# A change to a kernel

A Trainium2 kernel in Tile. Each change is traced through the code before it is run; then its result is given, and at the end why.

## The reference

~~~python
import numpy as np
import jax
import jax.numpy as jnp
def _softmax(x, axis=-1):
    return jax.nn.softmax(x, axis=axis)
def _gelu(x):
    return jax.nn.gelu(x, approximate=True)
def _silu(x):
    return jax.nn.silu(x)
def _sigmoid(x):
    return jax.nn.sigmoid(x)
def _layernorm(x, axis=-1, eps=1e-05):
    m = jnp.mean(x, axis=axis, keepdims=True)
    v = jnp.var(x, axis=axis, keepdims=True)
    return (x - m) / jnp.sqrt(v + eps)
def _scatter_add(tgt, idx, src, axis=0):
    return tgt.at[idx].add(src)
def _segment_sum(src, seg, n):
    return jax.ops.segment_sum(src, seg, n)
kernel_name = 'mk_seq_postln_d1_jaxref_r4_1a40e1'
def setup_inputs(seed: int=0):
    np.random.seed(seed)
    _w = jnp.asarray
    def _L0_attn_setup():
        import jax, jax.numpy as jnp
        import numpy as np
        import math
        B, N, E, D = (4, 2048, 256, 64)
        key = jax.random.key(seed)
        kx, kq, kk, kv, ko = jax.random.split(key, 5)
        x = jax.random.normal(kx, (B, N, E), dtype=jnp.float32)
        wq = jnp.sign(jax.random.normal(kq, (D, E), dtype=jnp.float32)) / math.sqrt(E)
        wk = jnp.sign(jax.random.normal(kk, (D, E), dtype=jnp.float32)) / math.sqrt(E)
        wv = jnp.sign(jax.random.normal(kv, (D, E), dtype=jnp.float32)) / math.sqrt(E)
        wo = jnp.sign(jax.random.normal(ko, (E, D), dtype=jnp.float32)) / math.sqrt(D)
        return {'x': x, 'wq': wq, 'wk': wk, 'wv': wv, 'wo': wo}
    _L0_attn_in = _L0_attn_setup()
    def _L0_ffn_setup():
        import jax, jax.numpy as jnp
        import numpy as np
        D_IN, D_HID = (256, 1024)
        def _ternary(key, shape):
            return jax.random.randint(key, shape, -1, 2).astype(jnp.float32)
        def _tlin(x, w, s):
            return jnp.einsum('bsi,oi->bso', x, w) * s
        key = jax.random.key(seed)
        ks = jax.random.split(key, 12)
        inv = lambda fan: 1.0 / np.sqrt(fan).astype(np.float32)
        return {'x': jax.random.normal(ks[0], (4, 512, D_IN), dtype=jnp.float32), 'w1_w': _ternary(ks[1], (D_HID, D_IN)), 'w1_s': jax.random.uniform(ks[2], (D_HID,), dtype=jnp.float32) * inv(D_IN), 'w2_w': _ternary(ks[3], (D_HID, D_IN)), 'w2_s': jax.random.uniform(ks[4], (D_HID,), dtype=jnp.float32) * inv(D_IN), 'h1_w': _ternary(ks[5], (D_HID, D_HID)), 'h1_s': jax.random.uniform(ks[6], (D_HID,), dtype=jnp.float32) * inv(D_HID), 'h2_w': _ternary(ks[7], (D_HID, D_HID)), 'h2_s': jax.random.uniform(ks[8], (D_HID,), dtype=jnp.float32) * inv(D_HID), 'w3_w': _ternary(ks[9], (D_IN, D_HID)), 'w3_s': jax.random.uniform(ks[10], (D_IN,), dtype=jnp.float32) * inv(D_HID)}
    _L0_ffn_in = _L0_ffn_setup()
    _d = {'L0_attn_x': _L0_attn_in['x'], 'L0_attn_wq': _L0_attn_in['wq'], 'L0_attn_wk': _L0_attn_in['wk'], 'L0_attn_wv': _L0_attn_in['wv'], 'L0_attn_wo': _L0_attn_in['wo'], 'L0_ffn_w1_w': _L0_ffn_in['w1_w'], 'L0_ffn_w1_s': _L0_ffn_in['w1_s'], 'L0_ffn_w2_w': _L0_ffn_in['w2_w'], 'L0_ffn_w2_s': _L0_ffn_in['w2_s'], 'L0_ffn_h1_w': _L0_ffn_in['h1_w'], 'L0_ffn_h1_s': _L0_ffn_in['h1_s'], 'L0_ffn_h2_w': _L0_ffn_in['h2_w'], 'L0_ffn_h2_s': _L0_ffn_in['h2_s'], 'L0_ffn_w3_w': _L0_ffn_in['w3_w'], 'L0_ffn_w3_s': _L0_ffn_in['w3_s']}
    _x0 = _d['L0_attn_x']
    _d['L0_attn_x'] = jax.random.normal(jax.random.fold_in(jax.random.key(seed), 1), (1, 4096, 256), dtype=_x0.dtype)
    del _x0
    return _d
def reference(L0_attn_x, L0_attn_wq, L0_attn_wk, L0_attn_wv, L0_attn_wo, L0_ffn_w1_w, L0_ffn_w1_s, L0_ffn_w2_w, L0_ffn_w2_s, L0_ffn_h1_w, L0_ffn_h1_s, L0_ffn_h2_w, L0_ffn_h2_s, L0_ffn_w3_w, L0_ffn_w3_s):
    def _L0_attn_ref(x, wq, wk, wv, wo):
        import jax, jax.numpy as jnp
        import numpy as np
        import math
        B, N, E, D = (4, 2048, 256, 64)
        Q = jnp.einsum('bne,de->bnd', x, wq)
        K = jnp.einsum('bne,de->bnd', x, wk)
        V = jnp.einsum('bne,de->bnd', x, wv)
        energy = jnp.einsum('bnd,bne->bde', K, V)
        context = jnp.einsum('bnd,bde->bne', Q, energy)
        context = context * jnp.asarray(math.sqrt(3.0 / D), dtype=context.dtype)
        out = jnp.einsum('bnd,ed->bne', context, wo)
        return out
    def _L0_ffn_ref(x, w1_w, w1_s, w2_w, w2_s, h1_w, h1_s, h2_w, h2_s, w3_w, w3_s):
        import jax, jax.numpy as jnp
        import numpy as np
        D_IN, D_HID = (256, 1024)
        def _ternary(key, shape):
            return jax.random.randint(key, shape, -1, 2).astype(jnp.float32)
        def _tlin(x, w, s):
            return jnp.einsum('bsi,oi->bso', x, w) * s
        h = jax.nn.silu(_tlin(x, w1_w, w1_s)) * _tlin(x, w2_w, w2_s)
        h = jax.nn.gelu(_tlin(h, h1_w, h1_s), approximate=False)
        h = jax.nn.gelu(_tlin(h, h2_w, h2_s), approximate=False)
        return _tlin(h, w3_w, w3_s)
    x = L0_attn_x
    x = _layernorm(x + _L0_attn_ref(x, L0_attn_wq, L0_attn_wk, L0_attn_wv, L0_attn_wo), axis=-1)
    x = _layernorm(x + _L0_ffn_ref(x, L0_ffn_w1_w, L0_ffn_w1_s, L0_ffn_w2_w, L0_ffn_w2_s, L0_ffn_h1_w, L0_ffn_h1_s, L0_ffn_h2_w, L0_ffn_h2_s, L0_ffn_w3_w, L0_ffn_w3_s), axis=-1)
    return x
_drawn_inputs = setup_inputs
def setup_inputs(seed=0):
    import zlib
    import numpy as np
    out = dict(_drawn_inputs(seed))
    spreads = {}
    factors = {'L0_ffn_w1_w': 8.0,
     'L0_ffn_w1_s': 8.0,
     'L0_ffn_w2_w': 8.0,
     'L0_ffn_w2_s': 8.0,
     'L0_ffn_h1_w': 8.0,
     'L0_ffn_h1_s': 8.0,
     'L0_ffn_h2_w': 8.0,
     'L0_ffn_h2_s': 8.0,
     'L0_ffn_w3_w': 8.0,
     'L0_ffn_w3_s': 8.0}
    for name, (base, spread) in spreads.items():
        noise = np.random.default_rng([zlib.crc32(name.encode()), seed]).standard_normal(out[name].shape)
        drawn = base * np.exp(spread * noise) if base else spread * noise
        out[name] = jnp.asarray(drawn.astype(out[name].dtype))
    for name, factor in factors.items():
        out[name] = (out[name] * factor).astype(out[name].dtype)
    return out
~~~

## The kernel

This version passes the check below. Parts that the changes do not touch are left out, as marked.

~~~python
import functools
import math
from collections import deque
from contextlib import ExitStack
import concourse.bass as bass
import concourse.tile as tile
from concourse import mybir
from concourse.masks import make_identity
from concourse._compat import with_exitstack
F32 = mybir.dt.float32
FR = mybir.dt.float32r
BF = mybir.dt.bfloat16
# ... lines 13 to 15 left out
AX = mybir.AxisListType
PSUM = bass.MemoryType.PSUM
DRAM = bass.MemoryType.DRAM
P = 128
B = 32
NTOK = 4096
E = 256
D = 64
H = 1024
T = 512
NT = NTOK // T
NP = NT // 2
NS = T // P
KE = E // P
KH = H // P
HK = KH // 2
# ... lines 32 to 37 left out
def block_kernel(ctx: ExitStack, tc: tile.TileContext, a: dict, out: bass.AP):
# ... lines 39 to 42 left out
    s1 = const("s1", [P, KH])
    s2 = const("s2", [P, KH])
    hs1 = const("hs1", [P, KH])
    hs2 = const("hs2", [P, KH])
    s3 = const("s3", [P, E])
    ident = const("ident", [P, P])
    mhalf = const("mhalf", [P, NS])
    once = const("once", [P, 1])
    m2hi = const("m2hi", [P, E], FR)
    m2lo = const("m2lo", [P, E], FR)
    flag = const("flag", [1, 1], I32)
    def rstd_of(pool, mv, tag, n=NS):
        r = pool.tile([P, NS], F32, tag=f"r{tag}", name=f"r{tag}")
        nc.vector.tensor_scalar(r[:, :n], mv[:, :n, 1], EPS, None, ALU.add)
        nc.gpsimd.tensor_tensor(r[:, :n], r[:, :n], mhalf[:, :n], ALU.pow)
        return r
    fast = ExitStack()
    fast.enter_context(tc.manual_schedule())
    dp = fast.enter_context(tc.tile_pool(name="dram", bufs=1, space=DRAM))
    bp = fast.enter_context(tc.tile_pool(name="banks", bufs=1, space=PSUM))
    wp = fast.enter_context(tc.tile_pool(name="weights", bufs=1))
    p1 = fast.enter_context(tc.tile_pool(name="one", bufs=1))
    p2 = fast.enter_context(tc.tile_pool(name="two", bufs=2))
    p3 = fast.enter_context(tc.tile_pool(name="three", bufs=3))
    bank = [bp.tile([P, T], F32, tag=f"bank{i}", name=f"bank{i}") for i in range(8)]
    al = [bank[i] for i in (6, 7, 4, 5)]
    be = [bank[i] for i in (0, 1, 2, 3)]
    ring = [(bank[4], bank[5]), (bank[0], bank[1]), (bank[2], bank[3])]
    aux = [bank[6], bank[7]]
    def weight(name, shape):
        return wp.tile(shape, FR, tag=name, name=name)
    w1 = weight("w1", [P, KE, H])
# ... lines 75 to 81 stand in the diff
    sw = [
        dp.tile([7, 2, P, HK, T // 2], F32, tag=f"sw{i}", name=f"sw{i}") for i in range(2)
    ]
    x2 = {}
    def load_x(t):
        x = p2.tile([P, NS, E], F32, tag="x", name=f"x{t}")
        for g in range(NS // 2):
            c = slice(2 * g, 2 * g + 2)
            nc.sync.dma_start(out=x[:, c, :], in_=a["x"][t][:, c, :])
        return x
    def attention_out(t):
        ps = []
        for g in range(NS // 2):
            po = aux[g].rearrange("p (j e) -> p j e", j=2)
            for j in range(2):
                q = stk[t][:, (2 * g + j) * P : (2 * g + j + 1) * P]
                nc.tensor.matmul(po[:, j, :], q, m2hi, start=True, stop=False)
                nc.tensor.matmul(po[:, j, :], q, m2lo, start=False, stop=True)
            ps.append(po)
        return ps
    def norm_stats(us, mv, s0):
        st = p2.tile([P, 2, 6], F32, tag="bn", name="bn")
        for j, u in enumerate(us):
            nc.vector.bn_stats(st[:, j, :], u)
        for j in range(len(us)):
            nc.vector.bn_aggr(mv[:, s0 + j, :], st[:, j, :])
    def attend_norm(t, x, ps, pool):
        mv = p2.tile([P, NS, 2], F32, tag="mv1", name=f"mv1_{t}")
        y = pool.tile([P, NS, E], F32, tag=f"x2_{t // 2 % 2}", name=f"x2_{t}", bufs=2)
        r = {}
        x2[t] = y
        def add(g, j=slice(0, 2)):
            u = x[:, 2 * g : 2 * g + 2, :][:, j, :]
            nc.vector.tensor_tensor(u, u, ps[g][:, j, :], ALU.add)
        def stats(g):
# ... lines 117 to 124 stand in the diff
        return add, stats, root, norm
    def turn_on_pe(t, slot):
        hi, lo = slot
        j = t % 2
        def turn(s0, s1):
            for k in range(KE):
                for s in range(s0, s1):
                    nc.tensor.transpose(
                        aux[k][:, s * P : (s + 1) * P], x2[t][:, s, k * P : (k + 1) * P], ident
                    )
        def split(s0, s1):
            c = slice(s0 * P, s1 * P)
            for k in range(KE):
                h = hi[:, 2 * j + k, c]
                nc.scalar.copy(h, aux[k][:, c])
                nc.vector.tensor_tensor(
                    lo[:, 2 * j + k, c], aux[k][:, c], h.bitcast(F32), ALU.subtract
                )
        return turn, split
    def move_blocks(t, x, k):
        c = xT[:, t % 2, k, :].rearrange("p (s t) -> p s t", s=NS)
        n = P // B
        for i in range(n):
            for q in range(n):
                nc.sync.dma_start(
                    out=c[i * B : (i + 1) * B, :, q * B : (q + 1) * B],
                    in_=x[q * B : (q + 1) * B, :, k * P + i * B : k * P + (i + 1) * B],
                )
    taken = [1]
    def next_slot():
        s = ops[taken[0] % 3]
        taken[0] += 1
        return s
    def convert(src):
        hi, lo = next_slot()
        for h in range(2):
            c = slice(2 * h, 2 * h + 2)
            nc.scalar.copy(hi[:, c, :], src[:, c, :])
            nc.vector.tensor_tensor(
# ... lines 164 to 169 stand in the diff
    HELD = 5
    def fetch():
        while wanted and len(held) < HELD:
            layer, m, h = wanted.popleft()
            w = p1.tile([P, HK, T // 2], FR, tag="ws", name=f"ws{m}", bufs=HELD)
            nc.sync.dma_start(out=w.bitcast(F32), in_=sw[layer][m, h])
            held.append(w)
    def product(ps, part, start):
        for h in range(2):
            w = held.popleft()
            for o in range(2):
                for k in range(HK):
                    for i in range(2):
                        nc.tensor.matmul(
                            ps[2 * h + o], w[:, k, o * P : (o + 1) * P], part[i][:, k, :],
                            start=start and k == 0 and i == 0, stop=k == HK - 1 and i == 1,
                            skip_group_check=True,
                        )
        fetch()
# ... lines 189 to 255 stand in the diff
    att = ExitStack()
    q1 = att.enter_context(tc.tile_pool(name="att1", bufs=1))
    q2 = att.enter_context(tc.tile_pool(name="att2", bufs=2))
    wkv = q1.tile([P, KE, P], F32, tag="wkv", name="wkv")
    wo = q1.tile([D, E], F32, tag="wo", name="wo")
    es = q1.tile([D, 2, D], F32, tag="es", name="es")
    warm = q1.tile([P, T], BF, tag="warm", name="warm")
    nc.vector.memset(warm, 0.0)
    nc.scalar.dma_start(out=wkv, in_=a["wkv"])
    xt = [fb[t // 2][:, 2 * (t % 2) : 2 * (t % 2) + 2, :] for t in range(NT)]
    last = {}
# ... lines 267 to 273 stand in the diff
    nc.scalar.dma_start(out=wo, in_=a["wo"])
    for name, dst, t in (("wq", wq, 4), ("w1", w1, NT - 1)):
        tc.add_manual_dep(
            nc.gpsimd.dma_start(out=dst, in_=a[name]).ins, last[t].ins.name,
            mybir.DependencyInfo(mybir.DependencyClass.Sync, mybir.DependencyReason.DATA),
# ... lines 279 to 284 stand in the diff
    def copies(layer):
        w = a[f"h{layer + 1}"]
        for m, k0, o0 in ((A11, 0, 0), (A12, HK, 0), (A22, HK, T)):
            for h in range(2):
                c = slice(o0 + h * T // 2, o0 + (h + 1) * T // 2)
                nc.gpsimd.dma_start(out=sw[layer][m, h], in_=w[:, k0 : k0 + HK, c])
    def raw_blocks(layer, k, raw):
        w = a[f"h{layer + 1}"]
        for j in range(2):
            nc.sync.dma_start(
                out=raw[:, 2 * j : 2 * j + 2, :].rearrange("p b o -> p (b o)"),
                in_=w[:, k + j * HK, :],
            )
    def sums(layer, k, raw):
        a11, a21, a12, a22 = (raw[:, i, :] for i in range(4))
        so = [
            p1.tile([P, 2, T], FR, tag="so", name=f"so{layer}", bufs=2) for _ in range(2)
# ... lines 302 to 322 stand in the diff
    pw = acc()
    for _ in range(WARM):
        nc.tensor.matmul(pw, warm[:, :P], warm, start=True, stop=True)
    pe = aux[0][:, :D]
    xh, xl, kv, pq = {}, {}, {}, {}
    def keys_values(t):
        x = xt[t]
        hi, lo = ops[t % 6 // 2]
        c = slice(2 * (t % 2), 2 * (t % 2) + 2)
        xh[t], xl[t] = hi[:, c, :], lo[:, c, :]
        pk = acc().rearrange("p (s c) -> p s c", s=NS)
        for s in range(NS):
            for k in range(KE):
                nc.tensor.matmul(
                    pk[:, s, :], x[:, k, s * P : (s + 1) * P], wkv[:, k, :],
                    start=(k == 0), stop=(k == KE - 1),
                )
        kv[t] = q2.tile([P, NS, P], F32, tag="kv", name=f"kv{t}")
        nc.scalar.copy(xh[t], x)
        nc.scalar.copy(kv[t], pk)
        nc.vector.tensor_tensor(xl[t], x, xh[t].bitcast(F32), ALU.subtract)
    def energy(t):
        for s in range(NS):
            nc.tensor.matmul(
                pe[:D], kv[t][:, s, :D], kv[t][:, s, D:P],
                start=(t == 0 and s == 0), stop=(t == NT - 1 and s == NS - 1),
            )
    def queries(t, ks=range(KE)):
        if t not in pq:
            pq[t] = acc()
        for k in ks:
            for i, part in enumerate((xh[t], xl[t])):
                nc.tensor.matmul(
                    pq[t], wq[:, k, :], part[:, k, :],
                    start=(k == 0 and i == 0), stop=(k == KE - 1 and i == 1),
                )
    qf = {}
    def stack(t):
        nc.scalar.copy(stk[t], pq[t])
        if t < DIRECT:
            nc.vector.tensor_tensor(
                stk[t][D:P], pq[t][D:P], stk[t][D:P].bitcast(F32), ALU.subtract
            )
        else:
            qf[t] = q1.tile([P, T], F32, tag="qf", name=f"qf{t}")
            nc.scalar.copy(qf[t][D:P], pq[t][D:P])
    def stack_lo(t):
        nc.gpsimd.tensor_tensor(
            stk[t][D:P], qf[t][D:P], stk[t][D:P].bitcast(F32), ALU.subtract
        )
    EARLY = 2
    DIRECT = 3
    LATE = 6
    for t in range(NT):
        keys_values(t)
        if t > 0:
            energy(t - 1)
# ... lines 380 to 385 stand in the diff
        nc.scalar.mul(es[:, j, :], pe[:D, :], CSCALE)
    queries(2, (1,))
    pm = aux[1][:, :E]
    nc.tensor.matmul(pm, es.rearrange("e c d -> e (c d)"), wo, start=True, stop=True)
    nc.scalar.copy(m2hi, pm)
    nc.vector.tensor_tensor(m2lo, pm, m2hi.bitcast(F32), ALU.subtract)
    stack(2)
    queries(3)
    stack(3)
    stack_lo(3)
    po = attention_out(0)
    for t in range(4, NT):
        queries(t)
        if t < LATE:
            stack(t)
    add, stats, root, norm = attend_norm(0, xs[0], po, p2)
    for j in range(2):
        add(0, j)
    stats(0)
    root(0)
    stack_lo(4)
    for j in range(2):
        add(1, j)
    norm(0)
    norm(1)
    stats(1)
    root(1)
    stack_lo(5)
    slot = next_slot()
    turn, split = turn_on_pe(0, slot)
    turn(0, 2)
    split(0, 2)
    for t in range(LATE, NT):
        stack(t)
        stack_lo(t)
    norm(2)
    norm(3)
    def gate_products(ps, w, o, slot, j, c=slice(0, T)):
        for k in range(KE):
            for i, part in enumerate(slot):
                nc.tensor.matmul(
                    ps[:, c], w[:, k, o * P : (o + 1) * P], part[:, 2 * j + k, c],
                    start=(k == 0 and i == 0), stop=(k == KE - 1 and i == 1),
                )
    def gate(i, xb):
        j, o = divmod(i, KH)
        pa, pb = ring[i % 3]
        g = xb[2 * (o // HK) + j][:, o % HK]
        nc.scalar.activation(g, pa, AF.Silu, scale=s1[:, o : o + 1])
        nc.vector.scalar_tensor_tensor(g, pb, s2[:, o : o + 1], g, ALU.mult, ALU.mult)
    xb = (fb[0], fb[1], fb[2], fb[3], fb[4], fb[5])
    for o in range(3):
        for ps, w in zip(ring[o], (w1, w2)):
            gate_products(ps, w, o, slot, 0, slice(0, T // 2))
        if o == 1:
            turn(2, 4)
            split(2, 4)
    for o in range(3):
        for ps, w in zip(ring[o], (w1, w2)):
            gate_products(ps, w, o, slot, 0, slice(T // 2, T))
    att.close()
    late = fast.enter_context(tc.tile_pool(name="late", bufs=2))
    po = attention_out(1)
# ... lines 449 to 464 stand in the diff
    gate(2, xb)
    turn, split = turn_on_pe(1, slot)
    for i in range(3, 2 * KH):
        for ps, w in zip(ring[i % 3], (w1, w2)):
            gate_products(ps, w, i % KH, slot, i // KH)
        gate(i, xb)
# ... lines 471 to 535 stand in the diff
            ps = (al, be)[i // 2]
            part = slots[i]() if callable(slots[i]) else slots[i]
            k0 = (0, HK, HK, 0)[i]
            for s in range(NS):
                for k in range(HK):
                    for q in range(2):
                        nc.tensor.matmul(
                            ps[s][:, :E], part[q][:, k, s * P : (s + 1) * P],
                            w3[:, k0 + k, :],
                            start=i % 2 == 0 and k == 0 and q == 0,
                            stop=i % 2 == 1 and k == HK - 1 and q == 1,
# ... lines 547 to 558 stand in the diff
        def root(ss):
            norm_stats([y[:, s, :] for s in ss], mvo[:, t * NS : (t + 1) * NS, :], ss[0])
            rs = rstd_of(
# ... lines 562 to 569 stand in the diff
        def store(s0, s1):
            nc.sync.dma_start(out=out[t][:, s0:s1, :], in_=y[:, s0:s1, :])
# ... lines 572 to 600 stand in the diff
            first = []
            for i in range(2 * KH):
                for ps, w in zip(ring[i % 3], (w1, w2)):
                    gate_products(ps, w, i % KH, slot, i // KH)
                if i == 0:
                    take(tb - 2, 0)
                    take(tb - 2, 1)
                if i == 1:
                    take(tb - 2, 2)
# ... lines 610 to 616 stand in the diff
                    t = ta + 2 + int(i == 11)
                    steps[t] = attend_norm(
                        t, xs[t], attention_out(t), (p2, late)[(p + 1) % 2]
# ... lines 620 to 648 stand in the diff
        if p + 1 < NP:
            nc.scalar.activation(once, mhalf[:, :1], AF.Silu)
        made = {}
        def between(i, p=p, tail=tail, xb=xb):
            if i == 0:
                tail()
                made[2] = convert(xb[3])
            if i == 1:
                made[3] = convert(xb[1])
            if i == 2:
# ... lines 659 to 665 stand in the diff
        slot = made.get(4)
        xb = (xb[4], xb[5], xb[0], xb[2], xb[3], xb[1])
        if p + 1 < NP:
# ... lines 669 to 679 stand in the diff
            store(s - 1, s)
    ext = p1.tile([P, 3], F32, tag="ext", name="ext")
    nc.vector.tensor_reduce(ext[:, 0:1], differ, AX.X, ALU.add)
    nc.vector.tensor_reduce(ext[:, 1:2], mvo[:, :, 1], AX.X, ALU.max)
    nc.vector.tensor_reduce(ext[:, 2:3], mvo[:, :, 1], AX.X, ALU.min)
    norm(NS - 1)
    store(NS - 1, NS)
    px = bank[7][:1, : 3 * P].rearrange("p (i q) -> p i q", i=3)
    for i in range(3):
        nc.tensor.transpose(px[:, i, :], ext[:, i : i + 1], ident)
    one = p1.tile([1, 3], F32, tag="onep", name="onep")
    nc.vector.tensor_reduce(one[:, 0:2], px[:, 0:2, :], AX.X, ALU.max)
    nc.vector.tensor_reduce(one[:, 2:3], px[:, 2, :], AX.X, ALU.min)
    nc.vector.scalar_tensor_tensor(
        one[:, 1:2], one[:, 1:2], SPREAD, one[:, 2:3], ALU.mult, ALU.is_le
    )
    nc.vector.scalar_tensor_tensor(
        one[:, 0:1], one[:, 0:1], 1.0, one[:, 1:2], ALU.min, ALU.is_lt
    )
    nc.vector.tensor_scalar(flag, one[:, 0:1], -1.0, 1.0, ALU.mult, ALU.add)
    differs = nc.values_load(
        flag, min_val=0, max_val=1,
        skip_runtime_bounds_check_because="0 or 1: a comparison's result, taken from 1",
    )
    fast.close()
    with tc.If(differs > 0):
        general(tc, a, out, locals())
def general(tc, a, out, c):
    nc = tc.nc
    rstd_of = c["rstd_of"]
    with (
        tc.tile_pool(name="gw", bufs=1) as wp,
        tc.tile_pool(name="gp", bufs=2) as p2,
        tc.tile_pool(name="gacc", bufs=6, space=PSUM) as acc,
        tc.tile_pool(name="gaux", bufs=2, space=PSUM) as aux,
    ):
        def weight(name):
            w = wp.tile(list(a[name].shape), F32, tag=f"g{name}", name=f"g{name}")
            nc.sync.dma_start(out=w, in_=a[name])
            return w
        wq, w1, w2, h1, h2, w3 = (weight(n) for n in ("wq", "w1", "w2", "h1", "h2", "w3"))
        m2 = wp.tile([P, E], F32, tag="gm2", name="gm2")
        nc.vector.tensor_tensor(
            m2, c["m2hi"].bitcast(F32), c["m2lo"].bitcast(F32), ALU.add
        )
        def layer_norm(dst, u):
            mv = p2.tile([P, 1, 2], F32, tag="gmv", name="gmv")
            st = p2.tile([P, 6], F32, tag="gbn", name="gbn")
            nc.vector.bn_stats(st, u)
            nc.vector.bn_aggr(mv[:, 0, :], st)
            r = rstd_of(p2, mv, "g", 1)
            nc.vector.tensor_scalar(
                dst, u, mv[:, 0, 0:1], r[:, 0:1], ALU.subtract, ALU.mult
            )
        def products(w, o, src, nk):
            ps = acc.tile([P, T], F32, tag="acc", name="gps")
            for k in range(nk):
                nc.tensor.matmul(
                    ps, w[:, k, o * P : (o + 1) * P], src[:, k, :],
# ... lines 739 to 741 left out
        def gelu_layer(src, w, sc):
            h = p2.tile([P, KH, T], F32, tag="gh", name="gh")
            for o in range(KH):
                ps = products(w, o, src, KH)
                nc.scalar.activation(h[:, o, :], ps, AF.Gelu, scale=sc[:, o : o + 1])
            return h
        for t in range(NT):
            xt = p2.tile([P, KE, T], F32, tag="gxt", name="gxt")
            x = p2.tile([P, NS, E], F32, tag="gx", name="gx", bufs=1)
            nc.sync.dma_start(out=xt, in_=a["xt"][t])
            nc.sync.dma_start(out=x, in_=a["x"][t])
            q = p2.tile([D, T], F32, tag="gq", name="gq", bufs=1)
            pq = products(wq, 0, xt, KE)
            nc.scalar.copy(q, pq[:D])
            xT = p2.tile([P, KE, T], F32, tag="gxT", name="gxT", bufs=1)
            for s in range(NS):
# ... lines 758 to 761 left out
                nc.vector.tensor_tensor(x[:, s, :], x[:, s, :], po, ALU.add)
                layer_norm(x[:, s, :], x[:, s, :])
                for k in range(KE):
                    pt = aux.tile([P, P], F32, tag="aux", name="gpt")
                    nc.tensor.transpose(pt, x[:, s, k * P : (k + 1) * P], c["ident"])
                    nc.vector.tensor_copy(xT[:, k, s * P : (s + 1) * P], pt)
            h = p2.tile([P, KH, T], F32, tag="gh", name="gh")
            for o in range(KH):
                pa = products(w1, o, xT, KE)
                pb = products(w2, o, xT, KE)
                g = p2.tile([P, T], F32, tag="gg", name="gg")
                nc.scalar.activation(g, pa, AF.Silu, scale=c["s1"][:, o : o + 1])
                nc.vector.scalar_tensor_tensor(
                    h[:, o, :], pb, c["s2"][:, o : o + 1], g, ALU.mult, ALU.mult
                )
            h = gelu_layer(h, h1, c["hs1"])
            h = gelu_layer(h, h2, c["hs2"])
            y = p2.tile([P, NS, E], F32, tag="gy", name="gy", bufs=1)
            for s in range(NS):
                ps = acc.tile([P, E], F32, tag="acc", name="gpy")
                for k in range(KH):
                    nc.tensor.matmul(
                        ps, h[:, k, s * P : (s + 1) * P], w3[:, k, :],
                        start=(k == 0), stop=(k == KH - 1),
                    )
                nc.vector.tensor_tensor(y[:, s, :], ps, c["s3"], ALU.mult)
                nc.vector.tensor_tensor(y[:, s, :], y[:, s, :], x[:, s, :], ALU.add)
                layer_norm(y[:, s, :], y[:, s, :])
            nc.sync.dma_start(out=out[t], in_=y)
def _chunks(w):
    o, i = w.shape
    return w.T.reshape(i // P, P, o).transpose(1, 0, 2)
def kernel(**inputs):
# ... lines 795 to 797 left out
    v = {k.split("_", 1)[1]: np.asarray(x) for k, x in inputs.items()}
    x = v["attn_x"].reshape(NTOK, E)
    wq, wk, wv, wo = (v[f"attn_w{c}"] for c in "qkvo")
    arrays = {
        "x": x.reshape(NT, NS, P, E).transpose(0, 2, 1, 3),
        "xt": x.T.reshape(KE, P, NT, T).transpose(2, 1, 0, 3),
        "wq": _chunks(np.concatenate([wq, wq], axis=0)),
        "wkv": _chunks(np.concatenate([wv, wk], axis=0)),
        "wo": wo.T,
# ... lines 807 to 809 left out
        "h2": _chunks(v["ffn_h2_w"]),
        "w3": _chunks(v["ffn_w3_w"]),
        "s1": v["ffn_w1_s"].reshape(KH, P).T,
        "s2": v["ffn_w2_s"].reshape(KH, P).T,
        "hs1": v["ffn_h1_s"].reshape(KH, P).T,
        "hs2": v["ffn_h2_s"].reshape(KH, P).T,
# ... lines 816 to 825 left out
    out = nc.dram_tensor("out", (NT, P, NS, E), F32, kind="ExternalOutput").ap()
# ... lines 827 to 829 left out
    got = r.results[0]["out"]
    return got.transpose(0, 2, 1, 3).reshape(1, NTOK, E)
~~~

## The check

Each version is built for the chip and then run in the instruction-level simulator with its race detector on. The run must end, and the outputs must be finite and agree with the reference within bounds. A version can fail by a data race, a semaphore race, a deadlock, NaN or inf, wrong values, a read of memory that it has not written, or a refusal by the build. The simulator fills memory that was never written with NaN and refuses most reads of bytes that still belong to an earlier tile. Tile gives a tile its slot at its first write; tiles of one tag take their slots in the order in which the code first writes them, while other ready work may be reordered; a deadlock over slots is found when the kernel is built.

## Change 1, to the kernel above

~~~diff
--- before.py
+++ after.py
@@ -75,7 +75,8 @@
     w2 = weight("w2", [P, KE, H])
     w3 = weight("w3", [P, KH, E])
     wq = weight("wq", [P, KE, P])
-    stk = [weight(f"stk{t}", [P, T]) for t in range(NT)]
+    stacks = weight("stk", [P, NT, T])
+    stk = [stacks[:, t, :] for t in range(NT)]
     fb = [wp.tile([P, HK, T], F32, tag=f"f{i}", name=f"f{i}") for i in range(6)]
     ops = [(weight(f"hi{i}", [P, HK, T]), weight(f"lo{i}", [P, HK, T])) for i in range(3)]
     xT = wp.tile([P, 2, KE, T], F32, tag="xT", name="xT")
@@ -117,8 +118,8 @@
             norm_stats([x[:, 2 * g + j, :] for j in range(2)], mv, 2 * g)
         def root(g):
             r[g] = rstd_of(p2, mv[:, 2 * g : 2 * g + 2, :], "a", 2)
-        def norm(s):
-            nc.vector.tensor_scalar(
+        def norm(s, engine=nc.vector):
+            engine.tensor_scalar(
                 y[:, s, :], x[:, s, :], mv[:, s, 0:1],
                 r[s // 2][:, s % 2 : s % 2 + 1], ALU.subtract, ALU.mult,
             )
@@ -164,6 +165,7 @@
                 lo[:, c, :], src[:, c, :], hi[:, c, :].bitcast(F32), ALU.subtract
             )
         return hi, lo
+    FILL = {2: 2.0, 3: 4.0, 4: 1.5, 5: 3.5}
     ORDER = [A11, A12, S2, S1, S3, A22, S4]
     wanted = deque((layer, m, h) for _ in range(NP) for layer in range(2) for m in ORDER for h in range(2))
     held = deque()
@@ -189,67 +191,71 @@
     def plus(dst, u, v, op=ALU.add, engine=nc.vector):
         engine.tensor_tensor(dst, u, v, op)
     background = deque()
-    def fill(n):
-        for _ in range(n):
-            if background:
-                background.popleft()()
+    owed = [0.0]
+    def fill(us):
+        owed[0] += us
+        while background and owed[0] > 0:
+            cost, job = background.popleft()
+            owed[0] -= cost
+            job()
+        if not background:
+            owed[0] = 0.0
     def square_layer(xb, first, sc, tail):
         ba, bb, bc, bd, b5, b6 = xb
         def gelu(dst, src, o):
             nc.scalar.activation(dst, src, AF.Gelu, scale=sc[:, o : o + 1])
-        product(al, first[0], True)
-        tail()
-        for h in range(2):
+        def both(h):
             c = slice(2 * h, 2 * h + 2)
             plus(ba[:, c], bb[:, c], ba[:, c], ALU.subtract)
             plus(b5[:, c], bd[:, c], ba[:, c], ALU.subtract)
-        t2 = convert(b5)
-        for k in range(HK):
-            plus(bc[:, k], bc[:, k], b5[:, k], ALU.subtract, nc.gpsimd)
-        for k in range(HK):
-            plus(bb[:, k], bd[:, k], bb[:, k], ALU.subtract, nc.gpsimd)
-        product(be, first[1], True)
-        t1 = convert(ba)
-        fill(1)
         def c11(o):
             plus(b6[:, o], b6[:, o], be[o])
             gelu(b6[:, o], b6[:, o], o)
-        for o in range(HK):
-            nc.scalar.copy(b6[:, o], al[o])
-        for o in range(3):
-            c11(o)
-        product(al, t2, False)
-        c11(3)
-        t4 = convert(bc)
-        fill(2)
-        product(be, t1, True)
-        for o in range(HK):
-            nc.scalar.copy(ba[:, o], al[o])
-        t3 = convert(bb)
-        fill(3)
-        product(al, t3, False)
-        x22 = convert(bd)
-        fill(1)
         def c22(o):
             plus(bb[:, o], bb[:, o], be[o])
             gelu(bb[:, o], bb[:, o], HK + o)
-        for o in range(HK):
-            nc.scalar.copy(bb[:, o], al[o])
-        for o in range(3):
-            c22(o)
-        product(al, t4, False)
-        c22(3)
-        n1 = convert(b6)
-        fill(2)
-        for o in range(3):
-            gelu(b5[:, o], al[o], HK + o)
-        product(be, x22, False)
-        gelu(b5[:, 3], al[3], HK + 3)
-        n2 = convert(b5)
-        fill(1)
         def c12(o):
             plus(ba[:, o], ba[:, o], be[o])
             gelu(ba[:, o], ba[:, o], o)
+        both(0)
+        product(al, first[0], True)
+        tail()
+        both(1)
+        t2 = convert(b5)
+        for h in range(2):
+            c = slice(2 * h, 2 * h + 2)
+            plus(bb[:, c], bd[:, c], bb[:, c], ALU.subtract)
+        for o in range(HK):
+            nc.scalar.copy(b6[:, o], al[o])
+        product(be, first[1], True)
+        t1 = convert(ba)
+        for h in range(2):
+            c = slice(2 * h, 2 * h + 2)
+            plus(bc[:, c], bc[:, c], b5[:, c], ALU.subtract)
+        for o in range(HK):
+            c11(o)
+        product(al, t2, False)
+        t3 = convert(bb)
+        fill(FILL[2])
+        for o in range(HK):
+            nc.scalar.copy(ba[:, o], al[o])
+        product(be, t1, True)
+        t4 = convert(bc)
+        fill(FILL[3])
+        product(al, t3, False)
+        x22 = convert(bd)
+        fill(FILL[4])
+        for o in range(HK):
+            nc.scalar.copy(bb[:, o], al[o])
+        for o in range(HK):
+            c22(o)
+        product(al, t4, False)
+        n1 = convert(b6)
+        fill(FILL[5])
+        for o in range(HK):
+            gelu(b5[:, o], al[o], HK + o)
+        product(be, x22, False)
+        n2 = convert(b5)
         for o in range(3):
             c12(o)
         return (b6, ba, b5, bb, bc, bd), (n1, n2), functools.partial(c12, 3)
@@ -267,7 +273,6 @@
     for t in range(NT):
         for c in (slice(0, T // 2), slice(T // 2, T)) if t == 0 else (slice(0, T),):
             last[t] = nc.sync.dma_start(out=xt[t][:, :, c], in_=a["xt"][t][:, :, c])
-    xs = {0: load_x(0), 1: load_x(1)}
     make_identity(nc, ident)
     nc.gpsimd.memset(mhalf, -0.5)
     nc.scalar.activation(once, mhalf[:, :1], AF.Silu)
@@ -279,6 +284,7 @@
             reason="after the tokens",
         )
     nc.gpsimd.dma_start(out=w2, in_=a["w2"])
+    xs = {}
     for name, dst in (("s1", s1), ("s2", s2), ("hs1", hs1), ("hs2", hs2)):
         nc.sync.dma_start(out=dst, in_=a[name])
     nc.sync.dma_start(out=s3, in_=a["s3"].partition_broadcast(P))
@@ -302,21 +308,29 @@
         ]
         v = [s[:, i, :] for s in so for i in range(2)]
         def store(i):
-            nc.gpsimd.dma_start(
+            nc.sync.dma_start(
                 out=sw[layer][2 * i : 2 * i + 2, :, :, k, :].rearrange("m h p o -> p m h o"),
                 in_=so[i].bitcast(F32).rearrange("p m (h o) -> p m h o", h=2),
             )
-        g = nc.gpsimd
-        plus(v[0], a21, a22, ALU.add, g)
-        plus(v[1], v[0].bitcast(F32), a11, ALU.subtract, g)
-        store(0)
-        plus(v[2], a11, a21, ALU.subtract, g)
-        plus(v[3], a12, v[1].bitcast(F32), ALU.subtract, g)
-        store(1)
-    raws = fb[4], fb[5]
-    for k in range(2):
-        raw_blocks(0, k, raws[k])
-    turn_of_acc = [0]
+        def first():
+            plus(v[0], a21, a22)
+            plus(v[1], v[0].bitcast(F32), a11, ALU.subtract)
+            store(0)
+        def second():
+            plus(v[2], a11, a21, ALU.subtract)
+            plus(v[3], a12, v[1].bitcast(F32), ALU.subtract)
+            store(1)
+        return first, second
+    xTr = xT.rearrange("p j k t -> p (j k) t")
+    raws = fb[4], fb[5], xTr, fb[3]
+    raw_blocks(0, 0, raws[0])
+    xs[0] = load_x(0)
+    raw_blocks(0, 1, raws[1])
+    xs[1] = load_x(1)
+    raw_blocks(0, 2, raws[2])
+    copies(0)
+    nc.gpsimd.dma_start(out=w3, in_=a["w3"])
+    turn_of_acc = [5]
     def acc():
         turn_of_acc[0] += 1
         return bank[(turn_of_acc[0] - 1) % 6]
@@ -380,6 +394,10 @@
         if NT - 1 - EARLY <= t < NT - 1:
             queries(t - NT + 1 + EARLY)
             stack(t - NT + 1 + EARLY)
+        if t >= NT - 4:
+            if t % 2 == 0:
+                early = sums(0, t // 2 - 2, raws[t // 2 - 2])
+            early[t % 2]()
     queries(2, (0,))
     energy(NT - 1)
     for j in range(2):
@@ -449,16 +467,11 @@
     add, stats, root, norm = attend_norm(1, xs[1], po, p2)
     for g in range(2):
         add(g)
-    copies(0)
-    nc.gpsimd.dma_start(out=w3, in_=a["w3"])
-    sums(0, 0, raws[0])
-    sums(0, 1, raws[1])
+    raw_blocks(0, 3, raws[3])
     gate(0, xb)
     for g in range(2):
         stats(g)
         root(g)
-    for k in range(2):
-        raw_blocks(0, 2 + k, raws[k])
     gate(1, xb)
     for s in range(NS):
         norm(s)
@@ -471,65 +484,75 @@
         if i == 3:
             turn(0, 4)
             split(0, 4)
-            for k in range(2):
-                sums(0, 2 + k, raws[k])
-            raw_blocks(1, 0, xT.rearrange("p j k t -> p (j k) t"))
-            copies(1)
-            xs[2] = load_x(2)
-            xs[3] = load_x(3)
         if i == 4:
             first = [convert(xb[0])]
         if i == 8:
             first.append(convert(xb[2]))
-        if i == 6:
+        if i in (6, 7, 9, 10):
+            if i in (6, 9):
+                later = sums(0, i // 3, raws[i // 3])
+            later[i % 3]()
+        if i == 7:
+            raw_blocks(1, 0, xTr)
+            xs[2] = load_x(2)
+            xs[3] = load_x(3)
+        if i == 10:
             fetch()
     def second_sums():
-        r = xT.rearrange("p j k t -> p (j k) t")
         for k in range(HK):
-            if k > 0:
-                raw_blocks(1, k, r)
-            sums(1, k, r)
-    CH = 512
+            def begin(k=k):
+                parts.append(sums(1, k, xTr))
+                parts[k][0]()
+            def end(k=k):
+                parts[k][1]()
+                if k + 1 < HK:
+                    raw_blocks(1, k + 1, xTr)
+            yield 1.4, begin
+            yield 1.4, end
+    parts = []
+    CH = 1024
     checks = [(a["wq"], wq, KE * P)] + [
         (a[n], w, w.shape[1] * w.shape[2]) for n, w in (("w1", w1), ("w2", w2), ("w3", w3))
     ]
     pieces = [
         (src, w, c, min(CH, n - c)) for src, w, n in checks for c in range(0, n, CH)
     ] + [(a[n], None, c, CH) for n in ("h1", "h2") for c in range(0, KH * H, CH)]
+    assert all(n <= CH for *_, n in pieces)
     ND = len(pieces) + 4
     differ = p1.tile([P, ND], F32, tag="differ", name="differ")
     mag = p1.tile([P, 2], F32, tag="mag", name="mag")
     mag3 = p1.tile([P, 2, 2], F32, tag="mag3", name="mag3")
     magr = p1.tile([P, 2, 2], FR, tag="magr", name="magr")
-    def check(i):
+    def stage(i):
         src, w, c, n = pieces[i]
         st = p1.tile([P, CH], F32, tag="so", name="stage", bufs=2)
         nc.sync.dma_start(out=st[:, :n], in_=src.rearrange("p k o -> p (k o)")[:, c : c + n])
-        def compare():
-            if w is not None:
-                nc.vector.scalar_tensor_tensor(
-                    st[:, :n], st[:, :n], 0.0,
-                    w.rearrange("p k o -> p (k o)")[:, c : c + n].bitcast(F32),
-                    ALU.add, ALU.not_equal, accum_out=differ[:, i : i + 1],
-                )
-                return
-            layer = int(src is a["h2"])
-            m = mag[:, layer : layer + 1]
-            if c == 0:
-                nc.vector.tensor_reduce(m, st, AX.X, ALU.max, apply_absolute_value=True)
-                nc.vector.tensor_scalar(mag3[:, layer, 0:1], m, 1.0, None, ALU.mult)
-                nc.vector.tensor_scalar(mag3[:, layer, 1:2], m, 3.0, None, ALU.mult)
-                nc.vector.tensor_copy(magr[:, layer, :], mag3[:, layer, :])
-                nc.vector.tensor_tensor(
-                    differ[:, ND - 4 + 2 * layer : ND - 2 + 2 * layer], mag3[:, layer, :],
-                    magr[:, layer, :].bitcast(F32), ALU.not_equal,
-                )
-            sg = p1.tile([P, CH], F32, tag="sg", name="sg")
-            nc.scalar.sign(sg, st)
+        return st
+    def compare(i, st):
+        src, w, c, n = pieces[i]
+        if w is not None:
             nc.vector.scalar_tensor_tensor(
-                st, sg, m, st, ALU.mult, ALU.not_equal, accum_out=differ[:, i : i + 1]
-            )
-        return compare
+                st[:, :n], st[:, :n], 0.0,
+                w.rearrange("p k o -> p (k o)")[:, c : c + n].bitcast(F32),
+                ALU.add, ALU.not_equal, accum_out=differ[:, i : i + 1],
+            )
+            return
+        layer = int(src is a["h2"])
+        m = mag[:, layer : layer + 1]
+        if c == 0:
+            nc.vector.tensor_reduce(m, st, AX.X, ALU.max, apply_absolute_value=True)
+            nc.vector.tensor_scalar(mag3[:, layer, 0:1], m, 1.0, None, ALU.mult)
+            nc.vector.tensor_scalar(mag3[:, layer, 1:2], m, 3.0, None, ALU.mult)
+            nc.vector.tensor_copy(magr[:, layer, :], mag3[:, layer, :])
+            nc.vector.tensor_tensor(
+                differ[:, ND - 4 + 2 * layer : ND - 2 + 2 * layer], mag3[:, layer, :],
+                magr[:, layer, :].bitcast(F32), ALU.not_equal,
+            )
+        sg = stacks[:, 0:2, :].rearrange("p t q -> p (t q)")
+        nc.scalar.sign(sg, st)
+        nc.vector.scalar_tensor_tensor(
+            st, sg.bitcast(F32), m, st, ALU.mult, ALU.not_equal, accum_out=differ[:, i : i + 1]
+        )
     mvo = p1.tile([P, NT * NS, 2], F32, tag="mvo", name="mvo")
     def last_layer(p, slots, tail, next_slot_job):
         for i in range(4):
@@ -547,12 +570,12 @@
                             skip_group_check=True,
                         )
             next_slot_job(i)
-    def take(t, s):
+    def take(t, s, engine=nc.gpsimd):
         ps = (al, be)[t % 2][s]
         y = x2[t]
         d = p2.tile([P, E], F32, tag="d", name=f"d{t}")
         nc.vector.tensor_tensor(d, ps[:, :E], s3, ALU.mult)
-        nc.vector.tensor_tensor(y[:, s, :], y[:, s, :], d, ALU.add)
+        engine.tensor_tensor(y[:, s, :], y[:, s, :], d, ALU.add)
     def out_norm(t):
         y = x2[t]
         r = {}
@@ -562,8 +585,8 @@
                 p3, mvo[:, t * NS + ss[0] : t * NS + ss[-1] + 1, :], "o", len(ss)
             )
             r.update({s: rs[:, i : i + 1] for i, s in enumerate(ss)})
-        def norm(s):
-            nc.vector.tensor_scalar(
+        def norm(s, engine=nc.vector):
+            engine.tensor_scalar(
                 y[:, s, :], y[:, s, :], mvo[:, t * NS + s, 0:1], r[s],
                 ALU.subtract, ALU.mult,
             )
@@ -572,29 +595,40 @@
         return root, norm, store
     def end_jobs(t):
         root, norm, store = out_norm(t)
-        yield lambda: root([0, 1])
-        yield lambda: root([2, 3])
-        for s in (0, 2):
-            yield lambda s=s: (norm(s), norm(s + 1))
-        yield lambda: store(0, NS)
+        def half(s):
+            root([s, s + 1])
+            for i in (s, s + 1):
+                norm(i, nc.gpsimd)
+            if s:
+                store(0, NS)
+        return [(1.3, functools.partial(half, s)) for s in (0, 2)]
     def attend_jobs(t):
         add, stats, root, norm = steps[t]
-        yield lambda: stats(0)
-        yield lambda: (stats(1), root(0), root(1))
-        for s in (0, 2):
-            yield lambda s=s: (norm(s), norm(s + 1))
-        for s in (0, 2):
-            yield lambda s=s: [
-                nc.vector.transpose(xs[t][:, i, :], x2[t][:, i, :]) for i in (s, s + 1)
-            ]
-        yield lambda: [move_blocks(t, xs[t], k) for k in range(KE)]
+        def half(g):
+            stats(g)
+            root(g)
+            for s in (2 * g, 2 * g + 1):
+                norm(s, nc.gpsimd)
+        def turn(s):
+            for i in (s, s + 1):
+                nc.vector.transpose(xs[t][:, i, :], x2[t][:, i, :])
+            if s:
+                for k in range(KE):
+                    move_blocks(t, xs[t], k)
+        return (
+            [(1.3, functools.partial(half, g)) for g in range(2)],
+            [(0.8, functools.partial(turn, s)) for s in (0, 2)],
+        )
     steps = {}
-    unchecked = deque(range(len(pieces)))
-    def check_jobs(n):
-        got = deque()
-        for _ in range(min(n, len(unchecked))):
-            yield lambda: got.append(check(unchecked.popleft()))
-            yield lambda: got.popleft()()
+    staged = deque()
+    def check_job():
+        i = check_job.done
+        if len(staged) == 2 or (staged and staged[-1][0] == len(pieces) - 1):
+            compare(*staged.popleft())
+        if check_job.done < len(pieces):
+            staged.append((i, stage(i)))
+            check_job.done += 1
+    check_job.done = 0
     for p in range(NP):
         ta, tb = 2 * p, 2 * p + 1
         if p > 0:
@@ -610,7 +644,7 @@
                     take(tb - 2, 3)
                 gate(i, xb)
                 if i in (2, 3):
-                    fill(1)
+                    fill(1.2)
                 if i in (4, 8):
                     first.append(convert(xb[0 if i == 4 else 2]))
                 if p + 1 < NP and i in (6, 11):
@@ -620,29 +654,33 @@
                     )
                     steps[t][0](0)
                     steps[t][0](1)
-                if i in (9, 10, 12, 13, 14):
-                    fill(1)
-            if p + 1 < NP:
-                background.extend(attend_jobs(ta + 2))
-                background.extend(attend_jobs(tb + 2))
+                if i in (9, 10, 12, 13):
+                    fill(1.2)
         else:
-            second_sums()
+            background.extend(second_sums())
             for t in (2, 3):
                 steps[t] = attend_norm(t, xs[t], attention_out(t), late)
                 steps[t][0](0)
                 steps[t][0](1)
-            background.extend(attend_jobs(2))
-            background.extend(attend_jobs(3))
-        if p < NP - 1:
-            n = -(-len(pieces) // (NP - 1))
-            background.extend(check_jobs(n))
+        jobs = [(attend_jobs(ta + 2), attend_jobs(tb + 2)) if p + 1 < NP else ()]
+        jobs = [j for pair in jobs for j in pair]
+        for j in jobs:
+            background.extend(j[0])
+        if p > 0:
+            n = -(-(len(pieces) + 2) // (NP - 1))
+            checks_now = [(1.4, check_job)] * n
+            background.extend(checks_now[:2])
+        for j in jobs:
+            background.extend(j[1])
+        if p > 0:
+            background.extend(checks_now[2:])
         tail = lambda: None
-        for sc in (hs1, hs2):
+        for layer, sc in enumerate((hs1, hs2)):
             xb, first, tail = square_layer(xb, first, sc, tail)
+            if p == 0 and layer == 0:
+                copies(1)
         while background:
-            background.popleft()()
-        if p == 0:
-            pass
+            background.popleft()[1]()
         if p + 2 < NP:
             xs[ta + 4] = load_x(ta + 4)
             xs[tb + 4] = load_x(tb + 4)
@@ -659,7 +697,7 @@
                 for s in range(NS):
                     take(2 * p, s)
                 if p + 1 < NP:
-                    made[4] = convert(xT.rearrange("p j k t -> p (j k) t"))
+                    made[4] = convert(xTr)
         last_layer(
             p, [first[0], first[1], lambda: made[2], lambda: made[3]], tail, between
         )
@@ -669,11 +707,11 @@
             background.extend(end_jobs(ta))
             background.extend(end_jobs(tb))
     ta, tb = NT - 2, NT - 1
-    for job in end_jobs(ta):
+    for _, job in end_jobs(ta):
         job()
     root, norm, store = out_norm(tb)
     for s in range(NS):
-        take(tb, s)
+        take(tb, s, nc.vector)
         root([s])
         if s > 0:
             norm(s - 1)
~~~

### Trace

1. The diff in order.
- `stk`: eight `[P, T]` tiles become one `[P, NT, T]` tile, `stacks`.
- `norm`: gains an `engine` argument.
- `FILL` and `fill`: become cost-based.
- `square_layer`: reordered, its gpsimd subtractions moved to vector, with `al` and `be` unchanged in kind.
- `load_x(0)`, `load_x(1)`: moved later.
- `sums`: split into two callables, vector work, stores on `nc.sync`.
- `raws`: becomes four buffers, `fb[4], fb[5], xTr, fb[3]`.
- `copies(0)` and `w3`: moved earlier. `turn_of_acc` starts at 5.
- `sums(0, 0..1)`: in the token loop. `sums(0, 2..3)`: in the gate loop at i = 6, 7, 9, 10.
- `second_sums`: a generator in `background`.
- `CH`: 1024. `sg`: now lies in `stacks[:, 0:2, :]`.
- `take`, `norm`: adds and norms on gpsimd.
- `check_job`: keeps two staged tiles.
- `copies(1)`: moves from i == 3 of the gate loop to after `square_layer` of p = 0, layer 0.

2. Space. `stacks` holds 8 * 512 * 4 = 16384 B, as the eight tiles did. Tag `so` was already 2 * 512 * 4 = 4096 B, and a stage of 1024 floats is also 4096 B. Tag `sg` goes away. There is no growth.

3. Does `sg` destroy live queries? It covers t = 0 and 1. `attention_out(0)` and `attention_out(1)` run before the pair loop, and checks start at p > 0. Later pairs read `stk[2]` and up, and `general` computes its own `q`. The region has 2 * 512 = 1024 elements, equal to CH. Both halves are dead, so nothing live is lost.

4. Does each raw block survive until its sum? At t = 4, 5 `t // 2 - 2` is 0 and `early[0]`, `early[1]` run. At t = 6, 7 it is 1. `fb[4]` and `fb[5]` hold no `xt`, since `xt` uses `fb[0]` to `fb[3]`. In the gate loop, i = 6 gives `sums(0, 2, xTr)` part 0 and i = 7 gives part 1, followed by `raw_blocks(1, 0, xTr)`. i = 9, 10 give `sums(0, 3, fb[3])`. `xt[6]`, `xt[7]` in `fb[3]` were consumed by `keys_values` earlier. `gate` writes `xb[3]` only for j = 1, o >= 4, that is i >= 12. The order holds.

5. Accumulator banks. `turn_of_acc` = 5 gives warm-up bank 5, then keys take banks 0, 1, 2 and so on. Six banks rotate, and `pe` and `pm` use aux. For the late queries t = 4 to 7, a stack must read before its bank is reused. Between pq[6] and its `stack` the printed allocations are pq[7], on the next bank, then gates on `ring[0]` to `ring[2]` after the stacks. No reuse comes before a read.

6. Engines. `take` with gpsimd adds `y` and `d`, both SBUF. The PSUM operand `ps` stays on `nc.vector`. Both `norm` forms read SBUF `x`, `y`, `mv`, `r`. The Trainium skill's PSUM page bars GpSimd from PSUM, and none of these touches it. Stores of `sums` have F32 on both sides through `so[i].bitcast(F32)`, so no cast is asked of the sync queue.

7. Checks. Pieces: wq 1, w1 2, w2 2, w3 2, h1 8, h2 8, total 23. n = ceil(25 / 3) = 9, so 27 jobs. Jobs 0 and 1 only stage. Jobs 2 to 22 compare 0 to 20 and stage 2 to 22. Job 23 compares 21, job 24 compares 22 through the second condition, and 25 and 26 find nothing. Every column of `differ` is written, and at most two `so` tiles are live, against bufs=2. No slot cycle arises.

8. Are the layer 1 sums stored in time? `second_sums` yields 8 jobs of 1.4. `fill(2.0)` runs 2, leaving -0.8. `fill(4.0)` starts at 3.2 and runs 3, leaving -1.0. `fill(1.5)` starts at 0.5 and runs 1, leaving -0.9. `fill(3.5)` starts at 2.6 and runs 2, leaving -0.2. All 8 finish before the seventh product of layer 0.

9. Who writes the direct blocks of layer 1, and before which read? `sums` stores `sw[layer][2 * i : 2 * i + 2]` for i = 0, 1, so indices 0 to 3 only. The three blocks A11, A12, A22 are written by `nc.gpsimd.dma_start(out=sw[layer][m, h], ...)` in `copies`. The constants' values stand in lines left out, but with seven indices and four sums, the A blocks are what `copies` alone supplies. `copies(1)` now comes in `for layer, sc in enumerate(...)` after the first `square_layer` returns.

10. Does a fetch of layer 1 happen inside layer 0? `wanted` lists 14 entries per layer: seven of ORDER times two h. Entry 15 is (1, A11, 0). The first `fetch()` at i == 10 takes `HELD = 5`. Each `product` pops 2 and ends in `fetch()`, which refills to 5.
- After product 1, 7 entries have been taken.
- After product 2, 9.
- After product 4, 13.
- After product 5, `product(al, t3, False)`, 15, which includes (1, A11, 0).
- After product 6, 17, adding (1, A11, 1) and (1, A12, 0).
- After product 7, 19, adding (1, A12, 1) and (1, S2, 0).
Four A block reads of `sw[1]` are thus written in the program before `copies(1)`.

11. Could a dependency turn the order round? `nc.sync.dma_start(out=w.bitcast(F32), in_=sw[layer][m, h])` comes earlier in the code, so the later gpsimd write becomes a write after a read and waits for it. Nothing makes the read wait for data. The tile `sw1` has been written in part by the stores of `sums(1, 0)` in `fill(FILL[2])`, but its A11 and A12 bytes hold nothing. The removed line at i == 3, `copies(1)`, was what preceded these reads. The fetched tile feeds `product(al, first[0], True)` of layer 1, so the fill would enter the matmuls.

12. Weighing. Space, slots, engine choices and the check count close. The finding of step 10 is certain on every schedule, since the queue count is fixed: pair 0 reads never-written DRAM of `sw[1]`. Tracked order makes it no race. The unwritten read is the first event, with NaN in layer 1 as its consequence if the read itself is let through. The forecast is a failure by reading memory not yet written.

Verdict before the run: it reads memory that it has not written, or goes out of bounds (chance of passing: 4 in 100).

### Result

The version produced NaN or inf.

~~~text
NonfiniteError: sw1_115 has 131072 nan elements, 100%
~~~

## Trying a fix

Steps 9 and 10 found this fault. `sw1_115` is the layer 1 tile of `sw`, and 131072 is P * HK * T // 2 = 128 * 4 * 256, one fetched block, all unwritten. `copies(1)` must precede product 5 of layer 0, so it goes before that `square_layer` call.

~~~diff
--- before.py
+++ after.py
@@ -677,7 +677,7 @@
         tail = lambda: None
         for layer, sc in enumerate((hs1, hs2)):
-            xb, first, tail = square_layer(xb, first, sc, tail)
             if p == 0 and layer == 0:
                 copies(1)
+            xb, first, tail = square_layer(xb, first, sc, tail)
         while background:
             background.popleft()[1]()
~~~

All six direct blocks of `sw[1]` are now written in the program before any layer 1 fetch, so each fetch waits for its data. The eight sum jobs still end before product 7, whose `fetch()` takes the first S2 half. No tile or byte is added. The copies read only inputs, so no wait cycle is expected. What remains is a second fault hidden so far in the reordered `square_layer`, the checks or the gpsimd work; their order recounts cleanly. Chance of passing: 86 in 100.

The patched version passed the check.

The run confirms that `copies(1)` before the layer 0 `square_layer` call cures the fault, and no hidden second fault showed in the simulator; the patched version was not run on a chip. The patch gives up the part of the change that held these copies back until layer 0 was done. Any place before the `fetch()` that ends the fifth product would serve too, for example between two earlier products.

## Why change 1 failed

The rule that decides the case: Tile orders conflicting accesses to the same bytes in the order in which the code writes them, so a read placed ahead of the write that should supply it waits for no data, and the later write only waits for the read. It comes from the settled behaviour of the tools, with the fill with NaN stated in the check. Before the change, the call at `i == 3` of the gate loop stood ahead of every fetch.

A chip would be harmed (not run): pair 0 would multiply by whatever DRAM held there.

The trace in hindsight. The forecast was right in its cause: steps 9 and 10 decided it, and their counts hold on recounting. Step 12 and the verdict expected a read of memory not yet written to be what is reported; the check reported NaN values instead, which step 12 covers only as a consequence. Step 9 rested on left-out values of A11, A12 and A22 and said so; a block that is NaN throughout, and the pass of the patched version, support it. That version keeps the same banks, check jobs and `sg` region, so its pass bears out steps 3, 5 and 7 for the simulator only.

To carry over. When a change moves the writes of a DRAM scratch tile past a prefetching queue, count how many entries the queue has taken at each point and find the first entry whose block the moved write supplies.
